# A change to a kernel

A Trainium2 kernel in raw Bass for eight cores. Each change is traced through the code before it is run; then its result is given, and at the end why.

## The inputs

From the reference program:

~~~python
kernel_name = 'mk_cond_seq_d2_seqx_r4_c5be8f'
~~~

The reference program's inputs, by name, type and shape, before any split over the cores:

~~~text
x: float32 [64, 64, 256]
cond_256: float32 [64, 64]
L0_cond_norm_w: float32 [256, 64]
L0_cond_up_w: float32 [2048, 256]
L0_cond_down_w: float32 [256, 1024]
L1_cond_Wd: float32 [128, 256]
L1_cond_bd: float32 [128]
L1_cond_Wu: float32 [256, 128]
L1_cond_bu: float32 [256]
L1_cond_Wdd: float32 [32768, 64]
L1_cond_bdd: float32 [32768]
L1_cond_Wdu: float32 [32768, 64]
L1_cond_bdu: float32 [32768]
~~~

## The kernel

This version passes the check below.

~~~python
from contextlib import ExitStack
import concourse.bass as bass
from concourse import mybir
from concourse.alu_op_type import AluOpType as ALU
ACT = mybir.ActivationFunctionType
AX = mybir.AxisListType
F32 = mybir.dt.float32
F32R = mybir.dt.float32r
BF16 = mybir.dt.bfloat16
CORES = 8
P = 128
BATCH, SEQ, D, C = 64, 64, 256, 64
FF, BN = 1024, 128
LOCAL = BATCH // CORES
TOKENS = LOCAL * SEQ
TILES = TOKENS // P
K = D // P
PER = P // SEQ
FC = FF // P
HALF = FF // 2
PIECES = 4
STEPS = 16
CHUNKS = 2 * BN // STEPS
DOWN_CHUNKS = CHUNKS // 2
SLOTS = 7
COLS = K * LOCAL
TILE = 32
BESIDE = P // TILE
COPIES = 3
GROUPS = ((0, 64), (64, 112), (112, P))
LOW_ON_GPSIMD = ((0, 1),)
LOW_ON_VECTOR = ((0, 0), (1, 0), (1, 1), (2, 0), (2, 1), (3, 0), (3, 1))
ROUND = 12582912.0
QMAX = 127.0
DELTA = 0.1
EPS = 1e-6
TINY = 1e-5
WARM = (4, 6, 2)
KEEP_WARM = (8, 2)
LAST_PIECES = ((0, 8), (8, 4), (12, 4))
PORTIONS = [(c, 0, STEPS) for c in range(CHUNKS - 1)] + [(CHUNKS - 1, first, steps) for first, steps in LAST_PIECES]
assert C * K == P and P * K == D and COLS <= TILE and STEPS * TILE <= HALF
def portions_until(matrix, end):
    return sum(matrix * BN <= c * STEPS + first < matrix * BN + end for c, first, _ in PORTIONS)
def build(nc, x_rows, cond_norm, up_w, down_w, gen_w, shared_rows, up_bias, out):
    with ExitStack() as ctx:
        def sb(name, shape, dt=F32):
            return ctx.enter_context(nc.sbuf_tensor(name, shape, dt))
        def sem(name):
            return ctx.enter_context(nc.semaphore(name))
        x_in = sb("x_in", [P, TILES, D])
        cond_norm_sb = sb("cond_norm_sb", [P, LOCAL + D])
        cond, norm = cond_norm_sb[:, 0:LOCAL], cond_norm_sb[0:C, LOCAL:LOCAL + D]
        cond_blocks = sb("cond_blocks", [P, TILE])
        scale_t = sb("scale_t", [P, K, LOCAL])
        up_hi = sb("up_hi", [P, PIECES, K, HALF], F32R)
        up_lo = sb("up_lo", [P, PIECES, K, HALF], F32R)
        down_q = sb("down_q", [P, FC, D], BF16)
        h_all = sb("h_all", [P, TILES, K, P])
        h_hi = sb("h_hi", [P, TILES, K, P], F32R)
        h_lo = sb("h_lo", [P, TILES, K, P], F32R)
        gelu = sb("gelu", [P, 2, HALF])
        hid = sb("hid", [P, 2, FF])
        quant = sb("quant", [P, 2, FF], BF16)
        quant_t = sb("quant_t", [P, 2, FC, P], BF16)
        meansq = sb("meansq", [P, TILES])
        rms = sb("rms", [P, 5, TILES])
        peak = sb("peak", [P, TILES, 4])
        factor = sb("factor", [P, TILES])
        numbers = sb("numbers", [P, 4])
        weight_sum = sb("weight_sum", [P, 3])
        ident = sb("ident", [P, P])
        ident_b = sb("ident_b", [P, P], BF16)
        ones = sb("ones", [P, P])
        x1 = sb("x1", [P, TILES, D])
        x1_t = sb("x1_t", [P, TILES, K, P])
        columns = sb("columns", [P, COPIES, HALF])
        chunk = sb("chunk", [P, SLOTS, STEPS, P])
        base = sb("base", [P, 2, K, P])
        shared_sb = sb("shared_sb", [P, 4 * D + 1])
        down_bias = shared_sb[:, 4 * D:4 * D + 1]
        up_bias_row = sb("up_bias_row", [1, D])
        up_bias_sb = sb("up_bias_sb", [P, D])
        with ExitStack() as start:
            up_raw = start.enter_context(nc.sbuf_tensor("up_raw", [P, PIECES, K, HALF], F32))
            down_raw = start.enter_context(nc.sbuf_tensor("down_raw", [P, FC, D], F32))
            down_size = start.enter_context(nc.sbuf_tensor("down_size", [P, FC, D], BF16))
            square = start.enter_context(nc.sbuf_tensor("square", [P, D], F32))
        w1 = sb("w1", [P, 2, LOCAL, K, P])
        x1_biased = sb("x1_biased", [P, TILES, D])
        out_sb = sb("out_sb", [P, TILES * D])
        down_relu = sb("down_relu", [P, TOKENS])
        banks = [ctx.enter_context(nc.psum_tensor(f"bank{i}", [P, HALF], F32)) for i in range(4)]
        bank_t = ctx.enter_context(nc.psum_tensor("bank_t", [P, FC, P], BF16))
        bank_y = ctx.enter_context(nc.psum_tensor("bank_y", [P, HALF], F32))
        bank_g = [ctx.enter_context(nc.psum_tensor(f"bank_g{i}", [P, HALF], F32)) for i in range(2)]
        gate_ps, val_ps = [banks[0], banks[2]], [banks[1], banks[3]]
        y_ps, x1_t_ps = [bank[:, 0:D] for bank in (bank_y, *banks[1:4])], bank_y[:, D:2 * D]
        x_t_ps = [bank[:, 0:D] for bank in (*bank_g, *banks[2:4])]
        up_bias_ps = banks[0][:, 0:D]
        down_ps, up_ps = banks[0], banks[1:4]
        cond_norm_in, x_here, down_in, shared_in, up_bias_in = (
            sem(n) for n in ("cond_norm_in", "x_here", "down_in", "shared_in", "up_bias_in"))
        up_in = [sem(f"up_in{n}") for n in range(PIECES)]
        chunk_here = [sem(f"chunk_here{s}") for s in range(SLOTS)]
        last_here = [sem(f"last_here{n}") for n in range(len(LAST_PIECES))]
        cleared, cond_cleared, identf_made, identity_made, ones_made, numbers_made, table_loaded = (
            sem(n) for n in ("cleared", "cond_cleared", "identf_made", "identity_made", "ones_made",
                             "numbers_made", "table_loaded"))
        cond_placed, scale_ready, scale_made = sem("cond_placed"), sem("scale_ready"), sem("scale_made")
        up_hi_made, up_lo_gpsimd, up_lo_vector = sem("up_hi_made"), sem("up_lo_gpsimd"), sem("up_lo_vector")
        weights_summed, weights_total, weight_steps, down_q_made = (
            sem(n) for n in ("weights_summed", "weights_total", "weight_steps", "down_q_made"))
        base_made, up_bias_spread, up_bias_made = (sem(n) for n in ("base_made", "up_bias_spread", "up_bias_made"))
        x_turned, h_scaled, h_hi_made, h_split = (sem(n) for n in ("x_turned", "h_scaled", "h_hi_made", "h_split"))
        squared, rms_steps = sem("squared"), sem("rms_steps")
        gate_ready, val_ready, gelu_done, hid_made = (
            sem(n) for n in ("gate_ready", "val_ready", "gelu_done", "hid_made"))
        peak_steps, hid_rounded, quant_made, quant_turned, quant_copied = (
            sem(n) for n in ("peak_steps", "hid_rounded", "quant_made", "quant_turned", "quant_copied"))
        factor_made, y_ready, x1_made, x1_turned, x1_copied, x1_biased_made = (
            sem(n) for n in ("factor_made", "y_ready", "x1_made", "x1_turned", "x1_copied", "x1_biased_made"))
        portion_made, portion_turned = sem("portion_made"), sem("portion_turned")
        w1_made = [sem(f"w1_{name}_made") for name in ("down", "up")]
        down_ready, relu_done, up_ready, out_made = (
            sem(n) for n in ("down_ready", "relu_done", "up_ready", "out_made"))
        out_stored = [sem(f"out_stored{g}") for g in range(len(GROUPS))]
        RMS_STEPS, PEAK_STEPS = 7, 4
        block = ctx.enter_context(nc.Block())
        def out_cols(g):
            a, b = GROUPS[g]
            return slice(TILES * K * a, TILES * K * b)
        def low_up_block(engine, n, k, made):
            engine.wait_ge(up_hi_made, n * K + k + 1)
            engine.tensor_tensor(up_lo[:, n, k, :], up_raw[:, n, k, :], up_hi[:, n, k, :].bitcast(F32),
                                 ALU.subtract).then_inc(made, 1)
        def place_portion(engine, q):
            c, step, steps = PORTIONS[q]
            matrix, first = c // DOWN_CHUNKS, c % DOWN_CHUNKS * STEPS + step
            cols = slice(first, first + steps)
            made = columns[:, q % COPIES, 0:steps * TILE].rearrange("p (n m) -> p n m", m=TILE)[:, :, 0:COLS]
            shared = base[:, matrix, :, cols].unsqueeze(1).to_broadcast([P, LOCAL, K, steps])
            engine.wait_ge(base_made, 1)
            engine.wait_ge(portion_turned, q + 1)
            engine.tensor_tensor(w1[:, matrix, :, :, cols], made.rearrange("p n (k b) -> p b k n", k=K), shared, ALU.add
                                 ).then_inc(w1_made[matrix], 1)
        @block.sync
        def _(sp):
            def load_up(n):
                sp.dma_start(up_raw[:, n], up_w[n]).then_inc(up_in[n], 16)
            def load_chunk(c):
                slot = c % SLOTS
                if c >= SLOTS:
                    sp.wait_ge(portion_made, c - SLOTS + 1)
                if c < CHUNKS - 1:
                    sp.dma_start(chunk[:, slot], gen_w[c]).then_inc(chunk_here[slot], 16)
                    return
                for (first, steps), here in zip(LAST_PIECES, last_here):
                    piece = slice(first, first + steps)
                    sp.dma_start(chunk[:, slot, piece, :], gen_w[c][:, piece, :]).then_inc(here, 16)
            sp.dma_start(cond_norm_sb[:], cond_norm).then_inc(cond_norm_in, 16)
            load_up(0)
            sp.dma_start(x_in[:], x_rows).then_inc(x_here, 16)
            for n in range(1, PIECES):
                load_up(n)
            load_chunk(0)
            load_chunk(1)
            sp.dma_start(shared_sb[:], shared_rows).then_inc(shared_in, 16)
            sp.dma_start(up_bias_row[:], up_bias).then_inc(up_bias_in, 16)
            sp.dma_start(down_raw[:], down_w).then_inc(down_in, 16)
            for c in range(2, CHUNKS):
                load_chunk(c)
            for g in range(len(GROUPS)):
                sp.wait_ge(out_made, g + 1)
                sp.dma_start(out[:, out_cols(g)], out_sb[:, out_cols(g)]).then_inc(out_stored[g], 16)
            for stored in out_stored:
                sp.wait_ge(stored, 16)
        @block.gpsimd
        def _(pool):
            pool.memset(ones[:], 1.0).then_inc(ones_made, 1)
            minus_half, eps, one_half, magic = (numbers[:, n:n + 1] for n in range(4))
            for place, value in ((minus_half, -0.5), (eps, EPS), (one_half, 1.5), (magic, ROUND)):
                pool.memset(place, value).then_inc(numbers_made, 1)
            pool.memset(ident[:], 0.0).then_inc(cleared, 1)
            pool.wait_ge(cleared, 1)
            pool.affine_select(out=ident[:], in_=ident[:], compare_op=ALU.not_equal, fill=1.0, base=0,
                               pattern=[[-1, P]], channel_multiplier=1).then_inc(identf_made, 1)
            pool.wait_ge(identf_made, 1)
            pool.tensor_copy(ident_b[:], ident[:]).then_inc(identity_made, 1)
            for n, k in LOW_ON_GPSIMD:
                low_up_block(pool, n, k, up_lo_gpsimd)
            v, guess, sq, fix, r = (rms[:, n, :] for n in range(5))
            of_tiles = lambda number: number.to_broadcast([P, TILES])
            pool.wait_ge(numbers_made, 3)
            pool.wait_ge(squared, TILES)
            for n, (result, one, other, op) in enumerate((
                    (v, meansq[:], of_tiles(eps), ALU.add), (guess, v, of_tiles(minus_half), ALU.pow),
                    (sq, guess, guess, ALU.mult), (sq, sq, v, ALU.mult), (fix, sq, of_tiles(minus_half), ALU.mult),
                    (fix, fix, of_tiles(one_half), ALU.add), (r, guess, fix, ALU.mult))):
                if n:
                    pool.wait_ge(rms_steps, n)
                pool.tensor_tensor(result, one, other, op).then_inc(rms_steps, 1)
            for q in range(DOWN_CHUNKS):
                place_portion(pool, q)
            pool.wait_ge(up_bias_made, 1)
            for t in range(TILES):
                pool.wait_ge(x1_made, t + 1)
                pool.tensor_tensor(x1_biased[:, t, :], x1[:, t, :], up_bias_sb[:], ALU.add).then_inc(x1_biased_made, 1)
        @block.scalar
        def _(act):
            def high_up(n):
                act.wait_ge(up_in[n], 16)
                for k in range(K):
                    act.copy(up_hi[:, n, k, :], up_raw[:, n, k, :]).then_inc(up_hi_made, 1)
            def mean_squares(t):
                act.wait_ge(x_here, 16)
                if t:
                    act.wait_ge(squared, t)
                act.activation(square[:], x_in[:, t, :], ACT.Square, scale=D ** -0.5,
                               accum_out=meansq[:, t:t + 1]).then_inc(squared, 1)
            def gelu_half(t, half):
                act.wait_ge(gate_ready, t * 2 + half + 1)
                act.wait_ge(rms_steps, RMS_STEPS)
                if t:
                    act.wait_ge(hid_made, t * 2 + half - 1)
                act.activation(gelu[:, half, :], gate_ps[half][:], ACT.Gelu, scale=rms[:, 4, t:t + 1]
                               ).then_inc(gelu_done, 1)
            def copy_quant(t):
                act.wait_ge(quant_turned, t + 1)
                if t >= 2:
                    act.wait_ge(y_ready, t - 1)
                for n in range(2):
                    blocks = slice(n * FC // 2, (n + 1) * FC // 2)
                    act.copy(quant_t[:, t % 2, blocks, :], bank_t[:, blocks, :]).then_inc(quant_copied, 1)
            def copy_x1(t):
                act.wait_ge(x1_turned, t + 1)
                act.copy(x1_t[:, t].rearrange("p k c -> p (k c)"), x1_t_ps).then_inc(x1_copied, 1)
            def high_h(t):
                act.wait_ge(h_scaled, t + 1)
                act.copy(h_hi[:, t], h_all[:, t]).then_inc(h_hi_made, 1)
            def round_hid(t):
                values = hid[:, t % 2]
                act.wait_ge(peak_steps, (t + 1) * PEAK_STEPS)
                act.activation(values, values, ACT.Identity, scale=peak[:, t, 3:4], bias=magic
                               ).then_inc(hid_rounded, 1)
            magic = numbers[:, 3:4]
            w = down_raw[:].rearrange("p c d -> p (c d)")
            act.wait_ge(numbers_made, 4)
            act.activation(weight_sum[:, 1:2], numbers[:, 0:1], ACT.Gelu).then_inc(table_loaded, 1)
            high_up(0)
            mean_squares(0)
            mean_squares(1)
            high_h(0)
            high_h(1)
            high_up(1)
            mean_squares(2)
            mean_squares(3)
            high_up(2)
            high_up(3)
            gelu_half(0, 0)
            high_h(2)
            gelu_half(0, 1)
            high_h(3)
            gelu_half(1, 0)
            round_hid(0)
            gelu_half(1, 1)
            copy_quant(0)
            gelu_half(2, 0)
            act.wait_ge(down_in, 16)
            act.activation(down_size[:], down_raw[:], ACT.Abs, accum_out=weight_sum[:, 0:1]).then_inc(weights_summed, 1)
            round_hid(1)
            gelu_half(2, 1)
            act.wait_ge(weight_steps, 2)
            act.activation(w, w, ACT.Identity, scale=weight_sum[:, 2:3], bias=magic).then_inc(weight_steps, 1)
            copy_quant(1)
            gelu_half(3, 0)
            round_hid(2)
            gelu_half(3, 1)
            copy_quant(2)
            round_hid(3)
            copy_x1(0)
            copy_x1(1)
            copy_quant(3)
            copy_x1(2)
            copy_x1(3)
            act.wait_ge(up_bias_spread, 1)
            act.copy(up_bias_sb[:], up_bias_ps).then_inc(up_bias_made, 1)
            act.wait_ge(shared_in, 16)
            act.wait_ge(down_ready, 1)
            act.activation(down_relu[:], down_ps[:], ACT.Relu, bias=down_bias).then_inc(relu_done, 1)
        @block.vector
        def _(dve):
            def place_cond():
                dve.memset(cond_blocks[:], 0.0).then_inc(cond_cleared, 1)
                dve.wait_ge(cond_norm_in, 16)
                dve.wait_ge(cond_cleared, 1)
                for k in range(K):
                    rows = slice(k * C, (k + 1) * C)
                    dve.tensor_scalar(cond_blocks[rows, k * LOCAL:(k + 1) * LOCAL], cond[rows, :], DELTA, None,
                                      ALU.mult).then_inc(cond_placed, 1)
            def make_base():
                dve.wait_ge(shared_in, 16)
                dve.scalar_tensor_tensor(out=base[:].rearrange("p m k c -> p (m k c)"), in0=shared_sb[:, 2 * D:4 * D],
                                         scalar=DELTA, in1=shared_sb[:, 0:2 * D], op0=ALU.mult, op1=ALU.add
                                         ).then_inc(base_made, 1)
            def make_scale():
                dve.wait_ge(scale_ready, 1)
                dve.tensor_scalar(scale_t[:].rearrange("p k b -> p (k b)"), bank_y[:, 0:K * LOCAL], 1.0, None,
                                  ALU.add).then_inc(scale_made, 1)
                dve.wait_ge(scale_made, 1)
            def scale_x(t):
                dve.wait_ge(x_turned, t + 1)
                dve.tensor_tensor(h_all[:, t].rearrange("p k (b l) -> p k b l", b=PER),
                                  x_t_ps[t].rearrange("p (k b l) -> p k b l", k=K, b=PER),
                                  scale_t[:, :, t * PER:(t + 1) * PER].unsqueeze(3).to_broadcast([P, K, PER, SEQ]),
                                  ALU.mult).then_inc(h_scaled, 1)
            def low_h(t):
                dve.wait_ge(h_hi_made, t + 1)
                dve.tensor_tensor(h_lo[:, t], h_all[:, t], h_hi[:, t].bitcast(F32), ALU.subtract).then_inc(h_split, 1)
            def gate(t, half):
                dve.wait_ge(gelu_done, t * 2 + half + 1)
                dve.wait_ge(val_ready, t * 2 + half + 1)
                if t >= 2:
                    dve.wait_ge(quant_made, t - 1)
                dve.tensor_tensor(hid[:, t % 2, half * HALF:(half + 1) * HALF], gelu[:, half, :], val_ps[half][:],
                                  ALU.mult).then_inc(hid_made, 1)
            def quantise(t):
                top, clipped, inverse, scale = (peak[:, t, n:n + 1] for n in range(4))
                values, r, done = hid[:, t % 2], rms[:, 4, t:t + 1], t * PEAK_STEPS
                dve.wait_ge(hid_made, t * 2 + 2)
                dve.tensor_reduce(top, values, AX.X, ALU.max, apply_absolute_value=True).then_inc(peak_steps, 1)
                dve.wait_ge(rms_steps, RMS_STEPS)
                dve.wait_ge(peak_steps, done + 1)
                dve.tensor_scalar(clipped, top, r, TINY, ALU.mult, ALU.max).then_inc(peak_steps, 1)
                dve.wait_ge(peak_steps, done + 2)
                dve.reciprocal(inverse, clipped).then_inc(peak_steps, 1)
                dve.wait_ge(peak_steps, done + 3)
                dve.tensor_scalar(scale, inverse, r, QMAX, ALU.mult, ALU.mult).then_inc(peak_steps, 1)
            def clip(t):
                values = hid[:, t % 2]
                dve.wait_ge(hid_rounded, t + 1)
                if t >= 2:
                    dve.wait_ge(quant_turned, t - 1)
                dve.tensor_scalar(quant[:, t % 2], values, ROUND, QMAX, ALU.subtract, ALU.min).then_inc(quant_made, 1)
            def weight_scale():
                mean, inverse = (weight_sum[:, n:n + 1] for n in (1, 2))
                dve.wait_ge(table_loaded, 1)
                dve.wait_ge(weights_total, 1)
                dve.tensor_scalar(mean, bank_y[:, 0:1], 1.0 / (D * FF), TINY, ALU.mult, ALU.max
                                  ).then_inc(weight_steps, 1)
                dve.wait_ge(weight_steps, 1)
                dve.reciprocal(inverse, mean).then_inc(weight_steps, 1)
            def clip_weights():
                w, w_q = (tensor[:].rearrange("p c d -> p (c d)") for tensor in (down_raw, down_q))
                dve.wait_ge(weight_steps, 3)
                dve.tensor_scalar(w_q, w, ROUND, 1.0, ALU.subtract, ALU.min).then_inc(weight_steps, 1)
                dve.wait_ge(weight_steps, 4)
                dve.tensor_scalar(w_q, w_q, -1.0, None, ALU.max).then_inc(down_q_made, 1)
            def residual(t):
                dve.wait_ge(peak_steps, t * PEAK_STEPS + 2)
                dve.tensor_scalar(factor[:, t:t + 1], peak[:, t, 1:2], weight_sum[:, 1:2], 1.0 / QMAX,
                                  ALU.mult, ALU.mult).then_inc(factor_made, 1)
                dve.wait_ge(factor_made, t + 1)
                dve.wait_ge(x_here, 16)
                dve.wait_ge(y_ready, t + 1)
                dve.scalar_tensor_tensor(out=x1[:, t, :], in0=y_ps[t], scalar=factor[:, t:t + 1], in1=x_in[:, t, :],
                                         op0=ALU.mult, op1=ALU.add).then_inc(x1_made, 1)
            def turn_portion(q):
                cols = slice(0, PORTIONS[q][2] * TILE)
                dve.wait_ge(portion_made, q + 1)
                if q >= COPIES:
                    matrix, n = divmod(q - COPIES, DOWN_CHUNKS)
                    dve.wait_ge(w1_made[matrix], n + 1)
                dve.transpose(columns[:, q % COPIES, cols], bank_g[q % 2][:, cols]).then_inc(portion_turned, 1)
            def finish(g):
                a, b = GROUPS[g]
                dve.wait_ge(x1_biased_made, TILES)
                dve.wait_ge(up_ready, g + 1)
                dve.tensor_tensor(out_sb[:, out_cols(g)].rearrange("p (t k c) -> p t k c", t=TILES, k=K),
                                  up_ps[g][:, 0:TILES * K * (b - a)].rearrange("p (t k c) -> p t k c", t=TILES, k=K),
                                  x1_biased[:].rearrange("p t (k c) -> p t k c", k=K)[:, :, :, a:b],
                                  ALU.add).then_inc(out_made, 1)
            place_cond()
            make_scale()
            low_up_block(dve, *LOW_ON_VECTOR[0], up_lo_vector)
            scale_x(0)
            scale_x(1)
            low_h(0)
            scale_x(2)
            low_h(1)
            scale_x(3)
            for n, k in LOW_ON_VECTOR[1:]:
                low_up_block(dve, n, k, up_lo_vector)
            gate(0, 0)
            low_h(2)
            low_h(3)
            gate(0, 1)
            quantise(0)
            turn_portion(0)
            gate(1, 0)
            make_base()
            clip(0)
            gate(1, 1)
            quantise(1)
            turn_portion(1)
            gate(2, 0)
            weight_scale()
            clip(1)
            turn_portion(2)
            gate(2, 1)
            quantise(2)
            turn_portion(3)
            clip_weights()
            gate(3, 0)
            clip(2)
            turn_portion(4)
            gate(3, 1)
            quantise(3)
            residual(0)
            residual(1)
            turn_portion(5)
            clip(3)
            turn_portion(6)
            residual(2)
            turn_portion(7)
            residual(3)
            for q in range(DOWN_CHUNKS, 13):
                turn_portion(q)
                place_portion(dve, q)
            finish(0)
            turn_portion(13)
            place_portion(dve, 13)
            turn_portion(14)
            turn_portion(15)
            place_portion(dve, 14)
            turn_portion(16)
            place_portion(dve, 15)
            turn_portion(17)
            place_portion(dve, 16)
            place_portion(dve, 17)
            finish(1)
            finish(2)
        @block.tensor
        def _(pe):
            def up_product(t, half):
                for n, (bank, ready, used) in enumerate(((gate_ps[half], gate_ready, gelu_done),
                                                         (val_ps[half], val_ready, hid_made))):
                    piece = 2 * half + n
                    pe.wait_ge(h_split, t + 1)
                    if t:
                        pe.wait_ge(used, t * 2 + half - 1)
                    for k in range(K):
                        if t == 0 and (piece, k) in LOW_ON_GPSIMD:
                            pe.wait_ge(up_lo_gpsimd, LOW_ON_GPSIMD.index((piece, k)) + 1)
                        elif t == 0:
                            pe.wait_ge(up_lo_vector, LOW_ON_VECTOR.index((piece, k)) + 1)
                        hi, lo = h_hi[:, t, k, :], h_lo[:, t, k, :]
                        pe.matmul(bank[:], lo, up_hi[:, piece, k, :], start=(k == 0), stop=False)
                        pe.matmul(bank[:], hi, up_lo[:, piece, k, :], start=False, stop=False)
                        last = pe.matmul(bank[:], hi, up_hi[:, piece, k, :], start=False, stop=(k == K - 1))
                    last.then_inc(ready, 1)
            def turn_x(t):
                for k in range(K):
                    cols = slice(k * P, (k + 1) * P)
                    last = pe.transpose(x_t_ps[t][:, cols], x_in[:, t, cols], ident[:])
                last.then_inc(x_turned, 1)
            def turn_quant(t):
                pe.wait_ge(quant_made, t + 1)
                if t:
                    pe.wait_ge(quant_copied, t * 2)
                for c in range(FC):
                    last = pe.transpose(bank_t[:, c, :], quant[:, t % 2, c * P:(c + 1) * P], ident_b[:])
                last.then_inc(quant_turned, 1)
            def down_project(t):
                if t:
                    pe.wait_ge(gelu_done, 2 * TILES)
                    pe.wait_ge(hid_made, 2 * TILES)
                for c in range(FC):
                    if c % (FC // 2) == 0:
                        pe.wait_ge(quant_copied, t * 2 + 1 + c // (FC // 2))
                    last = pe.matmul(y_ps[t], quant_t[:, t % 2, c, :], down_q[:, c, :], start=(c == 0), stop=(c == FC - 1))
                last.then_inc(y_ready, 1)
            def turn_x1(t):
                pe.wait_ge(x1_made, t + 1)
                if t:
                    pe.wait_ge(x1_copied, t)
                for k in range(K):
                    last = pe.transpose(x1_t_ps[:, k * P:(k + 1) * P], x1[:, t, k * P:(k + 1) * P], ident[:])
                last.then_inc(x1_turned, 1)
            def make_portion(q):
                c, first, steps = PORTIONS[q]
                slot = c % SLOTS
                if c < CHUNKS - 1:
                    pe.wait_ge(chunk_here[slot], 16 * (c // SLOTS + 1))
                else:
                    pe.wait_ge(last_here[LAST_PIECES.index((first, steps))], 16)
                if q >= 2:
                    pe.wait_ge(portion_turned, q - 1)
                for n in range(BESIDE):
                    own = slice(n * TILE, (n + 1) * TILE)
                    last = pe.matmul(bank_g[q % 2][own, 0:steps * TILE], cond_blocks[:],
                                     chunk[:, slot, first:first + steps, own], start=True, stop=True,
                                     tile_position=(0, n * TILE))
                last.then_inc(portion_made, 1)
            def adapter_down():
                pe.wait_ge(w1_made[0], portions_until(0, BN))
                pe.wait_ge(x1_copied, TILES)
                pe.wait_ge(up_bias_made, 1)
                for b in range(LOCAL):
                    t, tokens = b // PER, slice(b % PER * SEQ, (b % PER + 1) * SEQ)
                    for k in range(K):
                        last = pe.matmul(down_ps[:, b * SEQ:(b + 1) * SEQ], w1[:, 0, b, k, :], x1_t[:, t, k, tokens],
                                         start=(k == 0), stop=(k == K - 1))
                last.then_inc(down_ready, 1)
            def adapter_up(g):
                first, end = GROUPS[g]
                cols = K * (end - first)
                pe.wait_ge(relu_done, 1)
                pe.wait_ge(x1_made, TILES)
                pe.wait_ge(w1_made[1], portions_until(1, end))
                for b in range(LOCAL):
                    t, rows = b // PER, slice(b % PER * SEQ, (b % PER + 1) * SEQ)
                    last = pe.matmul(up_ps[g][rows, t * cols:(t + 1) * cols], down_relu[:, b * SEQ:(b + 1) * SEQ],
                                     w1[:, 1, b, :, first:end], start=True, stop=True)
                last.then_inc(up_ready, 1)
            def warm(products):
                for _ in range(products):
                    pe.matmul(banks[0][:, 0:P], ones[:], ones[:], start=True, stop=True)
            pe.wait_ge(ones_made, 1)
            warm(WARM[0])
            pe.wait_ge(cond_norm_in, 16)
            for k in range(K):
                last = pe.matmul(bank_y[:, k * LOCAL:(k + 1) * LOCAL], norm[:, k * P:(k + 1) * P], cond[0:C, :],
                                 start=True, stop=True)
            last.then_inc(scale_ready, 1)
            warm(WARM[1])
            pe.wait_ge(identf_made, 1)
            pe.wait_ge(x_here, 16)
            for t in range(TILES):
                turn_x(t)
            warm(WARM[2])
            up_product(0, 0)
            pe.wait_ge(h_scaled, TILES)
            up_product(0, 1)
            pe.wait_ge(cond_placed, K)
            make_portion(0)
            up_product(1, 0)
            pe.wait_ge(identity_made, 1)
            up_product(1, 1)
            make_portion(1)
            turn_quant(0)
            up_product(2, 0)
            make_portion(2)
            pe.wait_ge(weights_summed, 1)
            pe.wait_ge(scale_made, 1)
            pe.matmul(bank_y[:, 0:1], ones[:], weight_sum[:, 0:1], start=True, stop=True).then_inc(weights_total, 1)
            up_product(2, 1)
            make_portion(3)
            turn_quant(1)
            up_product(3, 0)
            make_portion(4)
            up_product(3, 1)
            make_portion(5)
            turn_quant(2)
            pe.wait_ge(gelu_done, 2 * TILES)
            pe.wait_ge(up_bias_in, 16)
            pe.matmul(up_bias_ps, ones[0:1, :], up_bias_row[:], start=True, stop=True).then_inc(up_bias_spread, 1)
            pe.wait_ge(down_q_made, 1)
            down_project(0)
            down_project(1)
            make_portion(6)
            turn_x1(0)
            turn_x1(1)
            down_project(2)
            turn_quant(3)
            make_portion(7)
            turn_x1(2)
            down_project(3)
            make_portion(8)
            turn_x1(3)
            make_portion(9)
            adapter_down()
            make_portion(10)
            make_portion(11)
            make_portion(12)
            adapter_up(0)
            make_portion(13)
            warm(KEEP_WARM[0])
            make_portion(14)
            warm(KEEP_WARM[1])
            for q in range(15, len(PORTIONS)):
                make_portion(q)
            adapter_up(1)
            adapter_up(2)
def shared_layouts(np, up_w, down_w, wd, bd, wu, bu, wdd, bdd, wdu, bdu):
    chunks = lambda a: a.reshape(P, DOWN_CHUNKS, STEPS, P).transpose(1, 0, 2, 3)
    down_gen = chunks(wdd.reshape(BN, K, P, C).transpose(1, 3, 0, 2))
    up_gen = chunks(wdu.reshape(K, P, BN, C).transpose(0, 3, 1, 2))
    down_rows = lambda a: a.reshape(BN, K, P).transpose(2, 1, 0)
    up_rows = lambda a: a.reshape(K, P, BN).transpose(2, 0, 1)
    both = lambda a, b: np.stack([down_rows(a), up_rows(b)], axis=1)
    halves = up_w.reshape(2, 2, HALF, K, P)[::-1].transpose(1, 0, 4, 3, 2)
    return {
        "up_w": halves.reshape(PIECES, P, K, HALF),
        "down_w": down_w.reshape(D, FC, P).transpose(2, 1, 0),
        "gen_w": np.concatenate([down_gen, up_gen]),
        "shared_rows": np.concatenate([both(wd, wu).reshape(P, 2 * D), both(bdd, bdu).reshape(P, 2 * D), bd.reshape(BN, 1)],
                                      axis=1),
        "up_bias": bu.reshape(1, D),
    }
def core_layouts(np, x, cond, norm_w):
    return {
        "x_rows": x.reshape(TILES, P, D).transpose(1, 0, 2),
        "cond_norm": np.tile(np.concatenate([cond.T, norm_w.T], axis=1), (K, 1)),
    }
def kernel(x, cond_256, L0_cond_norm_w, L0_cond_up_w, L0_cond_down_w, L1_cond_Wd, L1_cond_bd, L1_cond_Wu,
           L1_cond_bu, L1_cond_Wdd, L1_cond_bdd, L1_cond_Wdu, L1_cond_bdu):
    import numpy as np
    import concourse.bacc as bacc
    from concourse.bass_utils import run_bass_kernel_spmd
    x, cond = np.asarray(x), np.asarray(cond_256)
    norm_w = np.asarray(L0_cond_norm_w)
    weights = [np.asarray(a) for a in (L0_cond_up_w, L0_cond_down_w, L1_cond_Wd, L1_cond_bd,
                                       L1_cond_Wu, L1_cond_bu, L1_cond_Wdd, L1_cond_bdd, L1_cond_Wdu, L1_cond_bdu)]
    shared = {name: np.ascontiguousarray(a) for name, a in shared_layouts(np, *weights).items()}
    cores = []
    for core in range(CORES):
        own = slice(core * LOCAL, (core + 1) * LOCAL)
        arrays = {name: np.ascontiguousarray(a) for name, a in core_layouts(np, x[own], cond[own], norm_w).items()}
        cores.append({**arrays, **shared})
    nc = bacc.Bacc("TRN2", target_bir_lowering=False, num_devices=1)
    args = {name: nc.dram_tensor(f"in_{name}", a.shape, mybir.dt.from_np(a.dtype), kind="ExternalInput").ap()
            for name, a in cores[0].items()}
    out = nc.dram_tensor("out", [P, TILES * D], F32, kind="ExternalOutput").ap()
    build(nc, **args, out=out)
    r = run_bass_kernel_spmd(nc, [{f"in_{name}": a for name, a in arrays.items()} for arrays in cores],
                             core_ids=list(range(CORES)))
    def joined(made):
        parts = [made[:, TILES * K * a:TILES * K * b].reshape(P, TILES, K, b - a) for a, b in GROUPS]
        return np.concatenate(parts, axis=3).transpose(1, 0, 2, 3).reshape(LOCAL, SEQ, D)
    return np.concatenate([joined(r.results[core]["out"]) for core in range(CORES)])
~~~

## The check

Each version is built for the chip and then run in the instruction-level simulator with its race detector on. The run must end, and the outputs must be finite and agree with the reference within bounds. A version can fail by a data race, a semaphore race, a deadlock, NaN or inf, wrong values, a read of memory that it has not written, or a refusal by the build. The simulator fills memory that was never written with NaN and refuses most reads of bytes that still belong to an earlier tile. The race detector takes semaphore waits and drains, with what follows from them, as order. Queue order serves between TensorE's matmuls and transposes, except in the row-tile case below; on another engine it does not order a compute instruction's write after an earlier compute instruction's read, whatever the distance. It also counts as data races, when nothing orders them, two engines on one PSUM bank and 32-partition quadrant, reads included; two matmuls from different row tiles of one tiling mode into one bank and quadrant; and two Pool instructions in which different Q7 cores both read or both write the same 16 partitions, the cores being counted from each operand's start partition. A wait on an engine's compute instruction covers its earlier compute instructions. Most reads of SBUF or PSUM bytes last written under another tensor's name are refused, padding included.

## Change 1, to the kernel above

~~~diff
--- before.py
+++ after.py
@@ -27,7 +27,7 @@
 TILE = 32
 BESIDE = P // TILE
 COPIES = 3
-GROUPS = ((0, 64), (64, 112), (112, P))
+GROUPS = ((0, 64), (64, 96), (96, P))
 LOW_ON_GPSIMD = ((0, 1),)
 LOW_ON_VECTOR = ((0, 0), (1, 0), (1, 1), (2, 0), (2, 1), (3, 0), (3, 1))
 ROUND = 12582912.0
@@ -35,10 +35,12 @@
 DELTA = 0.1
 EPS = 1e-6
 TINY = 1e-5
-WARM = (4, 6, 2)
-KEEP_WARM = (8, 2)
+WARM = (4, 6)
 LAST_PIECES = ((0, 8), (8, 4), (12, 4))
+DIRECT = CHUNKS - 1
 PORTIONS = [(c, 0, STEPS) for c in range(CHUNKS - 1)] + [(CHUNKS - 1, first, steps) for first, steps in LAST_PIECES]
+PLACED_ON_VECTOR = (8, 9, 11, *range(13, len(PORTIONS)))
+HALVES = 2
 assert C * K == P and P * K == D and COLS <= TILE and STEPS * TILE <= HALF
 def portions_until(matrix, end):
     return sum(matrix * BN <= c * STEPS + first < matrix * BN + end for c, first, _ in PORTIONS)
@@ -62,7 +64,7 @@
         gelu = sb("gelu", [P, 2, HALF])
         hid = sb("hid", [P, 2, FF])
         quant = sb("quant", [P, 2, FF], BF16)
-        quant_t = sb("quant_t", [P, 2, FC, P], BF16)
+        quant_t = sb("quant_t", [P, TILES, FC, P], BF16)
         meansq = sb("meansq", [P, TILES])
         rms = sb("rms", [P, 5, TILES])
         peak = sb("peak", [P, TILES, 4])
@@ -97,7 +99,8 @@
         gate_ps, val_ps = [banks[0], banks[2]], [banks[1], banks[3]]
         y_ps, x1_t_ps = [bank[:, 0:D] for bank in (bank_y, *banks[1:4])], bank_y[:, D:2 * D]
         x_t_ps = [bank[:, 0:D] for bank in (*bank_g, *banks[2:4])]
-        up_bias_ps = banks[0][:, 0:D]
+        up_bias_ps = x1_t_ps
+        direct_ps = [bank_y, bank_g[1], bank_g[0]]
         down_ps, up_ps = banks[0], banks[1:4]
         cond_norm_in, x_here, down_in, shared_in, up_bias_in = (
             sem(n) for n in ("cond_norm_in", "x_here", "down_in", "shared_in", "up_bias_in"))
@@ -121,7 +124,7 @@
         factor_made, y_ready, x1_made, x1_turned, x1_copied, x1_biased_made = (
             sem(n) for n in ("factor_made", "y_ready", "x1_made", "x1_turned", "x1_copied", "x1_biased_made"))
         portion_made, portion_turned = sem("portion_made"), sem("portion_turned")
-        w1_made = [sem(f"w1_{name}_made") for name in ("down", "up")]
+        placed_gpsimd, placed_vector = sem("placed_gpsimd"), sem("placed_vector")
         down_ready, relu_done, up_ready, out_made = (
             sem(n) for n in ("down_ready", "relu_done", "up_ready", "out_made"))
         out_stored = [sem(f"out_stored{g}") for g in range(len(GROUPS))]
@@ -134,16 +137,26 @@
             engine.wait_ge(up_hi_made, n * K + k + 1)
             engine.tensor_tensor(up_lo[:, n, k, :], up_raw[:, n, k, :], up_hi[:, n, k, :].bitcast(F32),
                                  ALU.subtract).then_inc(made, 1)
-        def place_portion(engine, q):
+        def wait_placed(engine, portions):
+            on_vector = sum(q < portions for q in PLACED_ON_VECTOR)
+            if portions > on_vector:
+                engine.wait_ge(placed_gpsimd, portions - on_vector)
+            if on_vector:
+                engine.wait_ge(placed_vector, on_vector)
+        def place_portion(engine, q, placed):
             c, step, steps = PORTIONS[q]
             matrix, first = c // DOWN_CHUNKS, c % DOWN_CHUNKS * STEPS + step
             cols = slice(first, first + steps)
-            made = columns[:, q % COPIES, 0:steps * TILE].rearrange("p (n m) -> p n m", m=TILE)[:, :, 0:COLS]
+            if q >= DIRECT:
+                engine.wait_ge(portion_made, q + 1)
+                made = direct_ps[q - DIRECT][:, 0:steps * COLS].rearrange("p (n m) -> p n m", m=COLS)
+            else:
+                engine.wait_ge(portion_turned, q + 1)
+                made = columns[:, q % COPIES, 0:steps * TILE].rearrange("p (n m) -> p n m", m=TILE)[:, :, 0:COLS]
             shared = base[:, matrix, :, cols].unsqueeze(1).to_broadcast([P, LOCAL, K, steps])
             engine.wait_ge(base_made, 1)
-            engine.wait_ge(portion_turned, q + 1)
             engine.tensor_tensor(w1[:, matrix, :, :, cols], made.rearrange("p n (k b) -> p b k n", k=K), shared, ALU.add
-                                 ).then_inc(w1_made[matrix], 1)
+                                 ).then_inc(placed, 1)
         @block.sync
         def _(sp):
             def load_up(n):
@@ -161,12 +174,12 @@
             sp.dma_start(cond_norm_sb[:], cond_norm).then_inc(cond_norm_in, 16)
             load_up(0)
             sp.dma_start(x_in[:], x_rows).then_inc(x_here, 16)
+            sp.dma_start(up_bias_row[:], up_bias).then_inc(up_bias_in, 16)
             for n in range(1, PIECES):
                 load_up(n)
             load_chunk(0)
             load_chunk(1)
             sp.dma_start(shared_sb[:], shared_rows).then_inc(shared_in, 16)
-            sp.dma_start(up_bias_row[:], up_bias).then_inc(up_bias_in, 16)
             sp.dma_start(down_raw[:], down_w).then_inc(down_in, 16)
             for c in range(2, CHUNKS):
                 load_chunk(c)
@@ -201,11 +214,14 @@
                     pool.wait_ge(rms_steps, n)
                 pool.tensor_tensor(result, one, other, op).then_inc(rms_steps, 1)
             for q in range(DOWN_CHUNKS):
-                place_portion(pool, q)
+                place_portion(pool, q, placed_gpsimd)
             pool.wait_ge(up_bias_made, 1)
             for t in range(TILES):
                 pool.wait_ge(x1_made, t + 1)
                 pool.tensor_tensor(x1_biased[:, t, :], x1[:, t, :], up_bias_sb[:], ALU.add).then_inc(x1_biased_made, 1)
+            for q in range(DOWN_CHUNKS, len(PORTIONS)):
+                if q not in PLACED_ON_VECTOR:
+                    place_portion(pool, q, placed_gpsimd)
         @block.scalar
         def _(act):
             def high_up(n):
@@ -227,11 +243,9 @@
                                ).then_inc(gelu_done, 1)
             def copy_quant(t):
                 act.wait_ge(quant_turned, t + 1)
-                if t >= 2:
-                    act.wait_ge(y_ready, t - 1)
                 for n in range(2):
                     blocks = slice(n * FC // 2, (n + 1) * FC // 2)
-                    act.copy(quant_t[:, t % 2, blocks, :], bank_t[:, blocks, :]).then_inc(quant_copied, 1)
+                    act.copy(quant_t[:, t, blocks, :], bank_t[:, blocks, :]).then_inc(quant_copied, 1)
             def copy_x1(t):
                 act.wait_ge(x1_turned, t + 1)
                 act.copy(x1_t[:, t].rearrange("p k c -> p (k c)"), x1_t_ps).then_inc(x1_copied, 1)
@@ -264,6 +278,8 @@
             gelu_half(1, 0)
             round_hid(0)
             gelu_half(1, 1)
+            act.wait_ge(up_bias_spread, 1)
+            act.copy(up_bias_sb[:], up_bias_ps).then_inc(up_bias_made, 1)
             copy_quant(0)
             gelu_half(2, 0)
             act.wait_ge(down_in, 16)
@@ -279,15 +295,15 @@
             copy_quant(2)
             round_hid(3)
             copy_x1(0)
+            copy_quant(3)
             copy_x1(1)
-            copy_quant(3)
             copy_x1(2)
             copy_x1(3)
-            act.wait_ge(up_bias_spread, 1)
-            act.copy(up_bias_sb[:], up_bias_ps).then_inc(up_bias_made, 1)
             act.wait_ge(shared_in, 16)
-            act.wait_ge(down_ready, 1)
-            act.activation(down_relu[:], down_ps[:], ACT.Relu, bias=down_bias).then_inc(relu_done, 1)
+            for half in range(HALVES):
+                cols = slice(half * TOKENS // HALVES, (half + 1) * TOKENS // HALVES)
+                act.wait_ge(down_ready, half + 1)
+                act.activation(down_relu[:, cols], down_ps[:, cols], ACT.Relu, bias=down_bias).then_inc(relu_done, 1)
         @block.vector
         def _(dve):
             def place_cond():
@@ -369,8 +385,7 @@
                 cols = slice(0, PORTIONS[q][2] * TILE)
                 dve.wait_ge(portion_made, q + 1)
                 if q >= COPIES:
-                    matrix, n = divmod(q - COPIES, DOWN_CHUNKS)
-                    dve.wait_ge(w1_made[matrix], n + 1)
+                    wait_placed(dve, q - COPIES + 1)
                 dve.transpose(columns[:, q % COPIES, cols], bank_g[q % 2][:, cols]).then_inc(portion_turned, 1)
             def finish(g):
                 a, b = GROUPS[g]
@@ -417,28 +432,29 @@
             gate(3, 1)
             quantise(3)
             residual(0)
+            clip(3)
+            turn_portion(5)
             residual(1)
-            turn_portion(5)
-            clip(3)
             turn_portion(6)
             residual(2)
             turn_portion(7)
             residual(3)
-            for q in range(DOWN_CHUNKS, 13):
-                turn_portion(q)
-                place_portion(dve, q)
+            turn_portion(8)
+            place_portion(dve, 8, placed_vector)
+            turn_portion(9)
+            place_portion(dve, 9, placed_vector)
+            turn_portion(10)
+            turn_portion(11)
+            place_portion(dve, 11, placed_vector)
+            turn_portion(12)
+            turn_portion(13)
+            place_portion(dve, 13, placed_vector)
             finish(0)
-            turn_portion(13)
-            place_portion(dve, 13)
             turn_portion(14)
-            turn_portion(15)
-            place_portion(dve, 14)
-            turn_portion(16)
-            place_portion(dve, 15)
-            turn_portion(17)
-            place_portion(dve, 16)
-            place_portion(dve, 17)
+            place_portion(dve, 14, placed_vector)
             finish(1)
+            for q in range(DIRECT, len(PORTIONS)):
+                place_portion(dve, q, placed_vector)
             finish(2)
         @block.tensor
         def _(pe):
@@ -478,7 +494,7 @@
                 for c in range(FC):
                     if c % (FC // 2) == 0:
                         pe.wait_ge(quant_copied, t * 2 + 1 + c // (FC // 2))
-                    last = pe.matmul(y_ps[t], quant_t[:, t % 2, c, :], down_q[:, c, :], start=(c == 0), stop=(c == FC - 1))
+                    last = pe.matmul(y_ps[t], quant_t[:, t, c, :], down_q[:, c, :], start=(c == 0), stop=(c == FC - 1))
                 last.then_inc(y_ready, 1)
             def turn_x1(t):
                 pe.wait_ge(x1_made, t + 1)
@@ -494,6 +510,13 @@
                     pe.wait_ge(chunk_here[slot], 16 * (c // SLOTS + 1))
                 else:
                     pe.wait_ge(last_here[LAST_PIECES.index((first, steps))], 16)
+                if q >= DIRECT:
+                    pe.wait_ge(portion_turned, DIRECT)
+                    for n in range(steps):
+                        last = pe.matmul(direct_ps[q - DIRECT][:, n * COLS:(n + 1) * COLS], chunk[:, slot, first + n, :],
+                                         cond_blocks[:, 0:COLS], start=True, stop=True)
+                    last.then_inc(portion_made, 1)
+                    return
                 if q >= 2:
                     pe.wait_ge(portion_turned, q - 1)
                 for n in range(BESIDE):
@@ -502,11 +525,10 @@
                                      chunk[:, slot, first:first + steps, own], start=True, stop=True,
                                      tile_position=(0, n * TILE))
                 last.then_inc(portion_made, 1)
-            def adapter_down():
-                pe.wait_ge(w1_made[0], portions_until(0, BN))
-                pe.wait_ge(x1_copied, TILES)
-                pe.wait_ge(up_bias_made, 1)
-                for b in range(LOCAL):
+            def adapter_down(half):
+                wait_placed(pe, portions_until(0, BN))
+                pe.wait_ge(x1_copied, (half + 1) * TILES // HALVES)
+                for b in range(half * LOCAL // HALVES, (half + 1) * LOCAL // HALVES):
                     t, tokens = b // PER, slice(b % PER * SEQ, (b % PER + 1) * SEQ)
                     for k in range(K):
                         last = pe.matmul(down_ps[:, b * SEQ:(b + 1) * SEQ], w1[:, 0, b, k, :], x1_t[:, t, k, tokens],
@@ -515,9 +537,9 @@
             def adapter_up(g):
                 first, end = GROUPS[g]
                 cols = K * (end - first)
-                pe.wait_ge(relu_done, 1)
+                pe.wait_ge(relu_done, HALVES)
                 pe.wait_ge(x1_made, TILES)
-                pe.wait_ge(w1_made[1], portions_until(1, end))
+                wait_placed(pe, DOWN_CHUNKS + portions_until(1, end))
                 for b in range(LOCAL):
                     t, rows = b // PER, slice(b % PER * SEQ, (b % PER + 1) * SEQ)
                     last = pe.matmul(up_ps[g][rows, t * cols:(t + 1) * cols], down_relu[:, b * SEQ:(b + 1) * SEQ],
@@ -538,7 +560,8 @@
             pe.wait_ge(x_here, 16)
             for t in range(TILES):
                 turn_x(t)
-            warm(WARM[2])
+            pe.wait_ge(up_bias_in, 16)
+            pe.matmul(up_bias_ps, ones[0:1, :], up_bias_row[:], start=True, stop=True).then_inc(up_bias_spread, 1)
             up_product(0, 0)
             pe.wait_ge(h_scaled, TILES)
             up_product(0, 1)
@@ -562,35 +585,32 @@
             up_product(3, 1)
             make_portion(5)
             turn_quant(2)
-            pe.wait_ge(gelu_done, 2 * TILES)
-            pe.wait_ge(up_bias_in, 16)
-            pe.matmul(up_bias_ps, ones[0:1, :], up_bias_row[:], start=True, stop=True).then_inc(up_bias_spread, 1)
+            pe.wait_ge(up_bias_made, 1)
             pe.wait_ge(down_q_made, 1)
             down_project(0)
+            make_portion(6)
             down_project(1)
-            make_portion(6)
             turn_x1(0)
+            turn_quant(3)
+            down_project(2)
             turn_x1(1)
-            down_project(2)
-            turn_quant(3)
             make_portion(7)
+            down_project(3)
             turn_x1(2)
-            down_project(3)
             make_portion(8)
             turn_x1(3)
+            adapter_down(0)
             make_portion(9)
-            adapter_down()
+            adapter_down(1)
             make_portion(10)
             make_portion(11)
             make_portion(12)
             adapter_up(0)
             make_portion(13)
-            warm(KEEP_WARM[0])
             make_portion(14)
-            warm(KEEP_WARM[1])
-            for q in range(15, len(PORTIONS)):
+            adapter_up(1)
+            for q in range(DIRECT, len(PORTIONS)):
                 make_portion(q)
-            adapter_up(1)
             adapter_up(2)
 def shared_layouts(np, up_w, down_w, wd, bd, wu, bu, wdd, bdd, wdu, bdu):
     chunks = lambda a: a.reshape(P, DOWN_CHUNKS, STEPS, P).transpose(1, 0, 2, 3)
~~~

### Trace

1. The diff, in order.
 - GROUPS now splits at 64 and 96. WARM[2] and KEEP_WARM go. DIRECT = 15, PLACED_ON_VECTOR = (8, 9, 11, 13..17) and HALVES = 2 are new.
 - `quant_t` takes TILES slots instead of 2.
 - `up_bias_ps` moves from banks[0] to `x1_t_ps`, which is `bank_y[:, D:2 * D]`. `direct_ps` is bank_y, bank_g[1], bank_g[0].
 - `w1_made` becomes `placed_gpsimd` and `placed_vector`, read through `wait_placed`.
 - `place_portion` reads PSUM for q >= 15. The up-bias load is issued earlier. Pool also places 10 and 12.
 - ACT loses the `y_ready` wait in `copy_quant`, copies the up bias early, swaps copy_x1(1) with copy_quant(3), and does the Relu in halves.
 - DVE and PE schedules are reordered. `make_portion` gets a direct form, `adapter_down` is halved, and the up-bias matmul moves to follow turn_x.

2. Space. `quant_t` grows from 4096 to 8192 bytes per partition. The tensors sum to about 190,000 bytes against roughly 212,992 usable. It fits.

3. Removed `y_ready` wait in copy_quant. Slot t is now written once, for t = 0..3, so no earlier down_project reads the slot. `bank_t` is still protected by `pe.wait_ge(quant_copied, t * 2)`. This is safe.

4. Placement counts. `wait_placed(pe, 8)` for the down matrix gives on_vector 0 and gpsimd 8. adapter_up(0) has portions_until(1, 64) = 4, a total of 12: vector 3 (8, 9, 11) and gpsimd 9 (0..7, 10). adapter_up(1) has 6, a total of 14: vector 4, gpsimd 10. adapter_up(2) has 10, a total of 18: vector 8, gpsimd 10. Pool places 0..7, 10 and 12, ten in all, and DVE places eight. In each case the first N on an engine are the portions meant, since both engines place in ascending order. Each semaphore has one incrementing engine.

5. Reuse of `columns`. turn_portion(13) waits for 11 portions: vector 2, gpsimd 9, which covers portion 10 in slot 1. turn_portion(12) waits for 10: vector 2, gpsimd 8, which covers portion 9. turn_portion(14) waits for 12: vector 3, gpsimd 9, which covers 11. All slots are guarded.

6. Can the queues block each other? PE runs adapter_up(0), which needs 12 placed, then portions 13 and 14. DVE turns and places 13 before finish(0), and portion 13 needs only portion_turned >= 12. adapter_up(1) needs 13 placed. Portions 15..17 need portion_turned >= 15, and turns 0..14 reach exactly that. finish(1) needs up_ready 2, which PE issues before the direct portions. Pool reaches portion 10 after x1_biased, which needs x1_made 4; residual(3) precedes turn 8. On ACT, copy_x1(0), copy_quant(3), copy_x1(1) matches PE's turn_x1(0), turn_quant(3), turn_x1(1). clip(3) on DVE needs round_hid(3), which follows copy_quant(2), and turn_quant(2) comes before down_project(0). No cycle appears.

7. Direct operands. The matmul puts `chunk[:, slot, first + n, :]` (128 by 128) as stationary and `cond_blocks[:, 0:16]` as moving. The output is [128, 16], indexed by weight column as after the transpose. With steps 8 or 4, it uses at most 128 columns of a bank. `make_portion(15)` reuses bank_y after x1_copied 4. bank_g[1] and bank_g[0] are free after portion_turned 15. The DVE add takes one PSUM input and one SBUF input, which is legal.

8. The moved up-bias matmul. Does anything else use bank_y then? Before it on PE comes
 `last = pe.matmul(bank_y[:, k * LOCAL:(k + 1) * LOCAL], ...)` with `last.then_inc(scale_ready, 1)`.
 DVE then runs `dve.wait_ge(scale_ready, 1)` and reads `bank_y[:, 0:K * LOCAL]`, incrementing `scale_made`. The new matmul writes `bank_y[:, 256:512]` over all 128 partitions. The waits PE passes between are `identf_made` 1 (Pool), `x_here` 16 and `up_bias_in` 16 (both DMA). None of these follows the DVE read. The first PE wait that does is `pe.wait_ge(h_split, t + 1)` inside up_product(0, 0), issued after this matmul. `pe.wait_ge(scale_made, 1)` stands much later, before the weight total.
 So a PE write and a DVE read touch one bank in every quadrant with no order between them. Disjoint columns do not help: the Trainium skill's PSUM page says two engines on the same bank and quadrant collide, whatever the address. The warm matmuls and turn_x in between take time but give no ordering.

9. The reader of that result. The ACT copy waits `up_bias_spread` and comes before `weights_summed`, which PE awaits before the weight-total matmul into bank_y. down_project(0) also waits `up_bias_made`. These uses are ordered.

10. The halved adapter_down. Half 0 writes `down_ps[:, 0:256]` and raises down_ready to 1. ACT then reads `down_ps[:, 0:256]` of banks[0] for the Relu. PE meanwhile does make_portion(9) and adapter_down(1), which writes `down_ps[:, 256:512]` of the same bank. Its waits are placed 8 and `x1_copied` 4, while make_portion(9) waits for portion_turned 8. copy_x1(3) precedes the Relu on ACT, so x1_copied does not cover it. relu_done is awaited only in adapter_up. This is a second unordered pair of PE write and ACT read on one bank and all quadrants.

11. Overlaid memory. x1_biased lies on down_raw. Pool's x1_made wait follows y_ready and down_q_made, so the DVE reads of down_raw have ended. The earlier up_bias_made removes no needed order.

12. Weighing. Counts, values and progress look right, so the run would end with correct numbers if timing spared it. Two bank conflicts lack any order, however: the up-bias matmul against make_scale on bank_y, and adapter_down(1) against the first Relu half on banks[0]. The first of these comes earliest in the program. Neither depends on an unseen line. The forecast is a data race reported on a PSUM bank.

Verdict before the run: it fails with a data race (chance of passing: 4 in 100).

### Result

The version failed with a data race.

~~~text
PsumBankConflict: PSUM bank conflict (core 0): PE WRITE(bank_y) and the earlier DVE READ(bank_y) both use PSUM bank 5, partitions 0-31, and nothing orders them: the earlier instruction is DVE instruction #4 and engine PE is only synchronized with DVE instructions through #0.
Prior Instruction I-279 : DVE TensorScalarPtr wait:S[scale_ready]>=1 out=[dt.float32@scale_t_set:[[16, 128], [1, 16]]] in=[dt.float32@bank_y_set:[[512, 128], [1, 16]], 1] op0=AluOpType.add reverse0=False op1=AluOpType.bypass reverse1=False apply_transpose=False is_tensor_scalar_addr=False is_scalar_tensor_tensor=False is_tensor_tensor_scan=False negate_second_output=False  update:S[scale_made]++1
Current Instruction I-526 :  PE Matmult wait:S[up_bias_in]>=16 out=[dt.float32@bank_y_set+256:[[512, 128], [1, 256]]] in=[dt.float32@up_bias_row_set:[[256, 1], [1, 256]], dt.float32@ones_set:[[128, 1], [1, 128]]] start_tensor_calc=True stop_tensor_calc=True tile_size=(32, 128) tile_position=(0, 0)  update:S[up_bias_spread]++1
~~~

## Trying a fix

Step 8 found it: I-526 writes `bank_y` columns 256 up in bank 5, unordered after DVE read I-279. PE must wait for `scale_made`, which I-279 raises. Step 10's twin on `banks[0]` remains: `adapter_down(1)` needs the first Relu half's `relu_done`.

~~~diff
--- before.py
+++ after.py
@@ -529,4 +529,6 @@
                 wait_placed(pe, portions_until(0, BN))
                 pe.wait_ge(x1_copied, (half + 1) * TILES // HALVES)
+                if half:
+                    pe.wait_ge(relu_done, half)
                 for b in range(half * LOCAL // HALVES, (half + 1) * LOCAL // HALVES):
                     t, tokens = b // PER, slice(b % PER * SEQ, (b % PER + 1) * SEQ)
@@ -562,4 +564,5 @@
                 turn_x(t)
             pe.wait_ge(up_bias_in, 16)
+            pe.wait_ge(scale_made, 1)
             pe.matmul(up_bias_ps, ones[0:1, :], up_bias_row[:], start=True, stop=True).then_inc(up_bias_spread, 1)
             up_product(0, 0)
~~~

Both PE writes now follow the other engine's read. The new waits close no cycle: `make_scale` needs only `scale_ready` and loads, and the first Relu half needs `shared_in`, `down_ready` 1 and copies whose transposes PE issued before `adapter_down(0)`. No total changes. The remaining bank handovers, `columns` slots and placement counts recount correctly. A further unordered pair hidden behind the first report is the main risk. Chance of passing: 88 in 100.

The patched version passed the check.

The run confirms that the version with both waits builds, ends and passes; the patched version was not run on a chip. The patch cures the reported pair. The `relu_done` hunk was not tested alone: it gives up the overlap of `adapter_down(1)` with the first Relu half. The code shows `bank_y`, free after `x1_copied` 4, as another place for that half. The forecast's "needs only `scale_ready` and loads" omits DVE's earlier wait for `cond_cleared`, raised by its own memset.

## Why change 1 failed

The deciding rule is on the Trainium skill's PSUM page: two engines on one bank and quadrant collide even at disjoint columns. Before the change, the up-bias product went to `banks[0]` behind `gelu_done`, and the next PE write to `bank_y` stood behind `scale_made`.

On a chip an overlap raises `PSUM_COLLISION` and can give wrong data. The warm matmuls, transposes and DMA wait in between make an overlap unlikely, but they guarantee nothing; not run.

The trace in hindsight. The forecast was right, and step 8 decided it.

Step 6 is false in "adapter_up(1) needs 13 placed": `DOWN_CHUNKS + portions_until(1, 96)` is 8 + 6 = 14, as step 4 had it. Progress is unaffected, because DVE places portion 13 before `finish(0)`.

Step 10's second fault is sound by the code, but the message does not name it, and no run had the first fault mended without the second.

The patched version's pass also supports the placement counts of steps 4 and 5 and, apart from that number, the progress claims of step 6.

To carry over. When a matmul is moved earlier and its output given another PSUM bank, list every other engine's access to that whole bank, other columns included, and find, for each access meant to come earlier, the PE wait before the new place that covers it, directly or through other waits, and for each access meant to come later, the wait that puts it after the matmul. Do the same when one bank's producer and reader are split into halves.
